# A change to a kernel

A Trainium2 kernel in raw Bass. Each change is traced through the code before it is run; then its result is given, and at the end why.

## The inputs

The reference program's inputs, by name, type and shape:

~~~text
L0_attn_a_x: float32 [1, 2048, 128]
L0_attn_a_w_qkv: float32 [384, 128]
L0_attn_a_w_out: float32 [128, 128]
L0_attn_b_ln_scale: float32 [128]
L0_attn_b_ln_bias: float32 [128]
L0_attn_b_Wq: float32 [128, 1024]
L0_attn_b_Wkv: float32 [128, 512]
L0_attn_b_qn_scale: float32 [64]
L0_attn_b_qn_bias: float32 [64]
L0_attn_b_kn_scale: float32 [64]
L0_attn_b_kn_bias: float32 [64]
L0_attn_b_Wout: float32 [1024, 128]
L0_ffn_Wqkv: float32 [6, 128, 3072]
L0_ffn_q_scale: float32 [6, 64]
L0_ffn_k_scale: float32 [6, 64]
L0_ffn_Wo: float32 [6, 1024, 128]
L0_ffn_ln_g: float32 [6, 128]
L0_ffn_ln_b: float32 [6, 128]
L0_ffn_W1: float32 [6, 128, 682]
L0_ffn_b1: float32 [6, 682]
L0_ffn_W2: float32 [6, 341, 128]
L0_ffn_b2: float32 [6, 128]
~~~

## The kernel

This version passes the check below. Parts that the changes do not touch are left out, as marked.

~~~python
from contextlib import ExitStack
import numpy as np
import concourse.bass as bass
from concourse import mybir
F32 = mybir.dt.float32
F32R = mybir.dt.float32r
BF16 = mybir.dt.bfloat16
ALU = mybir.AluOpType
ACT = mybir.ActivationFunctionType
AX = mybir.AxisListType
S = 2048
D = 128
NCH = S // 128
NB = S // 512
DEPTH = 6
H, DH = 16, 64
# ... lines 17 to 20 left out
AH = 8
START = 1
NEG = -1.0e30
def shape_constants():
# ... lines 25 to 38 left out
    half = np.arange(0, DH, 2, dtype=f)
# ... lines 40 to 46 left out
    scale = base[None, :] ** power[:, None]
# ... lines 48 to 58 left out
    cols = [hi_q * 1.0 - lo_q, lo_q * 1.0, hi_k * 1.0 - lo_k, lo_k * 1.0,
            ((r == 24) | (r == 25)) * 1.0,
            np.where(i < 64, 1.0, -1.0), np.where(i < 64, 0.0, 1.0)]
    parts["rows"] = np.stack(cols, 1).astype(f)
    parts["sum_rows"] = ((i[:, None] // 32 == i[None, :] // 32) & (i[:, None] % 32 == 8)).astype(f)
    at, place = 0, {}
# ... lines 65 to 68 left out
def build(nc, A, out, place, stages=("A", "S0", "B", "S1")):
    n_const = A["shape_constants"].shape[1]
    ctx = ExitStack()
    with ctx:
        def sem(name):
            return ctx.enter_context(nc.semaphore(name))
        def sb(name, shape, dt=F32, at=ctx):
            return at.enter_context(nc.sbuf_tensor(name, shape, dt))
        consts = sb("consts", [128, n_const])
        def const(name):
            a, n = place[name]
            return consts[:, a:a + n]
        ident = const("ident")
        ident_b = sb("ident_b", [128, 128], BF16)
        mask_qk = sb("mask_qk", [128, 128], BF16)
        mask_kq = sb("mask_kq", [128, 128], BF16)
# ... lines 85 to 87 left out
        XM = sb("XM", [128, S])
# ... lines 89 to 91 left out
        normed = sb("normed", [128, S])
# ... lines 93 to 95 left out
        slot = [ctx.enter_context(nc.psum_tensor(f"slot{i}", [128, 1024], F32)) for i in range(4)]
        rows_dram = nc.dram_tensor("rows_dram", (2, 64, 128), F32).ap()
        B_RING = 4
        mem = ExitStack()
        x_nat = sb("x_nat", [128, NCH, D], F32, mem)
        wqkv_nat = sb("wqkv_nat", [128, 3, D], F32, mem)
        wout_nat = sb("wout_nat", [128, D], F32, mem)
        wq_rows = sb("wq_rows", [128, 16, 32], F32, mem)
        wk_rows = sb("wk_rows", [128, 16, 32], F32, mem)
# ... lines 105 to 126 stand in the diff
        mem = ExitStack()
        b_wq = sb("b_wq", [128, INNER], F32, mem)
        b_wkv = sb("b_wkv", [128, 512], F32, mem)
        b_wout = sb("b_wout", [128, 8, D], F32, mem)
        b_wmean = sb("b_wmean", [128, 20], F32, mem)
        b_cols = sb("b_cols", [128, 6], F32, mem)
        z2 = XA[:, 1:S + 1]
# ... lines 134 to 151 left out
        mem = ExitStack()
# ... lines 153 to 187 left out
        names = ("consts_in x_in wa_in setup_pool setup_dve setup_act xm_done "
# ... lines 189 to 194 left out
                 "gate_mm gelu_done hid_done w2_mm f_done stack_in stack_out "
                 "tr_x tr_wo wa_rows a_w a_qk a_round a_scaled a_split a_v a_vsb a_s1 a_max a_comb a_neg a_nt "
                 "a_hi a_lo a_dma a_s a_exp a_pv a_osb a_bc a_inv a_on a_y a_yadd "
# ... lines 198 to 205 stand in the diff
        block = ctx.enter_context(nc.Block())
        def pe_mean(pe, o, src):
            pe.matmul(o[:, 0:512], const("centre128"), src, start=True, stop=True).then_inc(s["ln_mean"], 1)
# ... lines 209 to 262 left out
        def dve_affine(dve, idx, dst, g, bias):
            def finish(b, c, r):
                cols = slice(b * 512, b * 512 + 512)
                dve.tensor_tensor(dst[:, cols], c, r, ALU.mult).then_inc(s["ln_half"], 1)
# ... lines 267 to 270 left out
        def dve_plain(dve, idx, dst):
            def finish(b, c, r):
                dve.tensor_tensor(dst[:, b * 512:b * 512 + 512], c, r, ALU.mult).then_inc(s["ln_half"], 1)
                dve.wait_ge(s["ln_half"], START + idx * NB + b + 1)
                dve.sem_inc(s["ln_done"], 1)
# ... lines 276 to 308 left out
        def sp_stack(sp, call):
# ... lines 310 to 348 left out
            def window_values(g, c):
                par = c % 2
                sp.wait_ge(s["v_sb"], START + g + c + 1)
                sp.sem_inc(s["passed"], 1)
# ... lines 353 to 552 left out
                    pe.sem_inc(s["passed"], 1)
# ... lines 554 to 624 left out
        def act_stack(act, call):
# ... lines 626 to 635 left out
            def step(layer, g, f, k, lo, hi):
# ... lines 637 to 735 left out
                if b is not None:
# ... lines 737 to 739 left out
                    act.activation(normed[:, 0:512], normed[:, 0:512], ACT.Identity, scale=ffn_cols[:, 0:1],
                                   bias=ffn_cols[:, 1:2]).then_inc(s["ln_done"], 1)
# ... lines 742 to 745 left out
        def pool_stack(pool, call):
# ... lines 747 to 752 left out
            def sin_half(i, c, done):
                src = raw[i].rearrange("p (h x d) -> p h x d", h=H, x=2)
# ... lines 755 to 812 left out
        def dve_stack(dve, call):
            n0 = norms_before(call)
            names_of = ("rot_q_cos", "rot_q_sin", "rot_k_cos", "rot_k_sin")
            def heads(a):
# ... lines 817 to 828 left out
            def step(layer, g, f, k, lo, hi):
# ... lines 830 to 883 left out
                if c is not None:
                    dve.wait_ge(s["y_mm"], START + g + c + 1)
                    t0 = (c % NCH) * 128
                    for p, o in ((slice(0, 64), 0), (slice(64, 128), 1)):
                        dve.tensor_tensor(XB[p, t0 + o:t0 + o + 128], XA[p, t0 + o:t0 + o + 128],
                                          slot[2][p, 512:640], ALU.add).then_inc(s["xb_done"], 1)
                b = at.block(7)
                if b is not None:
                    dve.wait_ge(s["ln_bc"], START + n0 + f + b + 1)
                    dve.wait_ge(s["ln_centred"], START + n0 + f + b + 1)
                    dve.wait_ge(s["value_mm"], START + 3 * (f + b))
# ... lines 895 to 900 left out
                if c is not None:
                    dve.wait_ge(s["k_evac"], START + g + c + 1)
                    dve.tensor_reduce(norm2[1][:, :], heads(sq[1][:, :]), AX.X, ALU.add).then_inc(s["ck_done"], 1)
# ... lines 904 to 925 left out
                if b is not None:
                    if b % NB == 0:
                        dve.wait_ge(s["b2_in"], START + 16 * (layer + DEPTH * call + b // NB + 1))
                    dve.wait_ge(s["w2_mm"], START + f + b + 1)
                    t0 = (b % NB) * 512
                    for p, o in ((slice(0, 64), 0), (slice(64, 128), 1)):
                        cols = slice(t0 + o, t0 + o + 512)
                        dve.scalar_tensor_tensor(out=XA[p, cols], in0=slot[3][p, 512:1024], scalar=ffn_cols[p, 2:3],
                                                 in1=XB[p, cols], op0=ALU.add, op1=ALU.add).then_inc(s["f_done"], 1)
# ... lines 935 to 943 left out
                if c is not None:
                    dve.wait_ge(s["xh_done"], START + g + c + 1)
                    dve.tensor_tensor(x_lo[c % 4][:, :], XA[:, c * 128:c * 128 + 128], x_hi[c % 4][:, :].bitcast(F32),
                                      ALU.subtract).then_inc(s["xc_done"], 1)
                c = at.chunk(4)
                if c is not None:
# ... lines 950 to 952 left out
                    dve.tensor_tensor(Os[:, :].rearrange("p (j x d) -> p j x d", x=2, d=DH),
                                      slot[1][:, :].rearrange("p (x j k) -> p j x k", x=2, k=64),
                                      row_inv[:, :].rearrange("p (j x) -> p j x", x=2).unsqueeze(3)
                                      .to_broadcast([128, 8, 2, DH]), ALU.mult).then_inc(s["on_done"], 1)
            def hide(layer, f, b, nth):
                j, a, m = VALUE_TILES[nth]
                if nth == 0 and b % NB == 0:
                    dve.wait_ge(s["value_b_in"], START + 48 * (layer + DEPTH * call + b // NB + 1))
# ... lines 961 to 963 left out
                dve.wait_ge(s["value_mm"], START + 3 * (f + b) + nth + 1)
                dve.scalar_tensor_tensor(out=hidden[0:m, j, :], in0=VALUE[j][0:m, :], scalar=b1[0:m, 0, j:j + 1],
                                         in1=gate[0:m, j, :], op0=ALU.add, op1=ALU.mult).then_inc(s["hid_done"], 1)
            dve.wait_ge(s["stack_in"], START + NB * (call + 1) * 2)
            dve.wait_ge(s["scales_in"], START + 96 * ((DEPTH + 1) * call + 1))
            for i, name in enumerate(names_of):
                dve.tensor_tensor(rot[i][:, :].rearrange("p (c d) -> p c d", d=DH),
                                  const(name).rearrange("p (c d) -> p c d", d=DH),
                                  qk_scales[:, i:i + 1, :].to_broadcast([128, NCH, DH]), ALU.mult)\
                   .then_inc(s["tables_done"], 1)
            read_steps(dve, call, step, 11)
            for b in range(NB):
                dve.wait_ge(s["f_done"], START + 2 * (BLOCKS * (call + 1) - NB + b + 1))
                for p, o in ((slice(0, 64), 0), (slice(64, 128), 1)):
                    dve.tensor_tensor(XM[p, b * 512:b * 512 + 512], XM[p, b * 512:b * 512 + 512],
# ... lines 979 to 988 stand in the diff
            sp.dma_start(wqkv_nat[:, :, :], A["w_qkv"].rearrange("(c p) d -> p c d", p=128)).then_inc(s["wa_in"], 16)
            sp.dma_start(wout_nat[:, :], A["w_out"]).then_inc(s["wa_in"], 16)
# ... lines 991 to 1000 stand in the diff
            for c in range(NCH):
                mm = pe.transpose(slot[c // 8][:, (c % 8) * 128:(c % 8) * 128 + 128], x_nat[:, c, :], ident)
            mm.then_inc(s["tr_x"], 1)
            pe.wait_ge(s["wa_in"], START + 32)
            for c in range(3):
                mm = pe.transpose(slot[2][:, c * 128:(c + 1) * 128], wqkv_nat[:, c, :], ident)
# ... lines 1007 to 1012 left out
        def act_setup(act):
            act.wait_ge(s["tr_x"], START + 1)
            for i in range(2):
                act.activation(XM[:, i * 1024:(i + 1) * 1024], slot[i][:, :], ACT.Copy).then_inc(s["setup_act"], 1)
            act.wait_ge(s["tr_wo"], START + 1)
            act.activation(wout_rows[:, :, :].rearrange("p g n -> p (g n)"), slot[3][:, 0:512], ACT.Copy)\
               .then_inc(s["setup_act"], 1)
        def dve_setup(dve):
# ... lines 1021 to 1027 stand in the diff
            dve.wait_ge(s["setup_dve"], START + 1)
            dve.wait_ge(s["wa_in"], START + 32)
            dve.tensor_copy(wout_pad[:, :, 0:AH], wout_nat[:, :].rearrange("p (h d) -> p h d", d=AH))\
               .then_inc(s["wa_rows"], 1)
            dve.wait_ge(s["consts_in"], START + 16)
            dve.tensor_copy(ident_b[:, :], ident)
            dve.tensor_copy(mask_qk[:, :], const("mask_qk"))
            dve.tensor_copy(mask_kq[:, :], const("mask_kq"))
# ... lines 1036 to 1038 left out
            wt = slot[2][:, 0:384].rearrange("p (c h d) -> p c h d", c=3, d=AH)
            for rep in range(3):
                rows = slice(AH * rep, AH * rep + AH)
                dve.tensor_scalar(wq_rows[:, :, rows], wt[:, 0], AH ** -0.5, None, ALU.mult)
# ... lines 1043 to 1239 stand in the diff
                eng.wait_ge(s["setup_act"], START + 3)
                eng.wait_ge(s["setup_dve"], START + 3)
            else:
# ... lines 1243 to 1249 left out
        def dve_into(dve, call):
            n = ln_into(call)
            xm_ready(dve, call)
            def finish(b, c, r):
# ... lines 1254 to 1258 left out
                dve.sem_inc(s["ln_half"], 1)
                dve.sem_inc(s["ln_done"], 1)
# ... lines 1261 to 1264 left out
        def sp_grouped(sp):
# ... lines 1266 to 1275 left out
            for m in range(PAIRS * NB):
                par, b, side = m // NB % 2, m % NB, m % 2
                sp.wait_ge(s["b_his"], START + m + 1)
                sp.sem_inc(s["passed"], 1)
# ... lines 1280 to 1284 left out
                sp.sem_inc(s["passed"], 1)
# ... lines 1286 to 1333 left out
        def pe_head(pe, head, o):
            kind, i, b = head
# ... lines 1336 to 1359 left out
        def act_head_high(act, head):
            kind, i, b = head
# ... lines 1362 to 1379 left out
                pool.sem_inc(s["passed"], 1)
# ... lines 1381 to 1394 left out
        def dve_head_low(dve, head):
            kind, i, b = head
# ... lines 1397 to 1409 left out
        def pe_max_unit(pe, pair, n, o):
            i, hh, u = n // 4, n // 2 % 2, n % 2
            par, kv = pair % 2, pair // 2 % 2
# ... lines 1413 to 1426 left out
        def pe_beside(pe, p, n):
# ... lines 1428 to 1430 left out
            last = NB * p + w - 1
# ... lines 1432 to 1474 left out
            if k == 14 and v:
                if first:
                    pe.wait_ge(s["ln_half"], norms_to(first))
                kv, half = v
# ... lines 1479 to 1491 left out
        def project(pe, last):
            pe.wait_ge(s["b_on"], START + last + 1)
            pe.wait_ge(s["b_invd"], START + 4 * (last + 1))
            pe.matmul(HEAD, b_wout[:, last // NB, :], Ob[:, :], start=True, stop=True).then_inc(s["b_y"], 1)
        def pe_grouped(pe):
# ... lines 1497 to 1520 left out
            def scores(p, n):
                at = B_UNITS * p + n
                qb, k, par, kv = n // 16, n % 16, p % 2, p // 2 % 2
                if at >= 2:
                    pe.wait_ge(s["b_exp"], START + at - 1)
                if k == 0:
                    pe.wait_ge(s["b_dma"], START + 64 * (NB * p + qb + 1))
                o = slot[n % 2]
                for hh in range(2):
                    pe.matmul(o[:, 512 * hh:512 * hh + 512], KA[kv][:, 128 * k:128 * k + 128],
                              QA[par][hh][:, 512 * qb:512 * qb + 512], start=True, stop=False)
                    mm = pe.matmul(o[:, 512 * hh:512 * hh + 512], KB[kv][:, 128 * k:128 * k + 128],
                                   QB[par][hh][:, 512 * qb:512 * qb + 512], start=False, stop=True)
                mm.then_inc(s["b_s"], 1)
            def values(at):
                p, window, k = at // B_UNITS, at // 16, at % 16
                if at % B_UNITS == 0:
                    pe.wait_ge(s["b_vsb"], START + 2 * (p // 2 + 1))
                pe.wait_ge(s["b_exp"], START + at + 1)
                if k == 0:
                    pe.wait_ge(s["b_rnd"], START + window)
                for hh in range(2):
                    mm = pe.matmul(slot[3][64 * hh:64 * hh + 64, 0:512], Vb[p // 2 % 2][:, k, :],
                                   Pb[:, at % B_RING, 512 * hh:512 * hh + 512], start=(k == 0), stop=(k == 15),
                                   skip_group_check=True)
                mm.then_inc(s["b_pv"], 1)
            def sums(last):
                pe.wait_ge(s["b_psum"], START + 15 * (last + 1))
                pe.wait_ge(s["b_yadd"], START + last)
                pe.wait_ge(s["ln_half"], norms_before_window(last // NB, last % NB + 1))
                for hh in range(2):
                    mm = pe.matmul(slot[3][64 * hh:64 * hh + 64, 512:1024], ones[:, 0:64],
                                   b_sum[:, last % 2, 512 * hh:512 * hh + 512], start=True, stop=True,
                                   skip_group_check=True)
                mm.then_inc(s["b_lsum"], 1)
# ... lines 1556 to 1577 left out
        def act_beside(act, p, n, before):
# ... lines 1579 to 1591 left out
            if before and k == 14 and v:
                kv, half = v
# ... lines 1594 to 1598 left out
        def act_grouped(act):
# ... lines 1600 to 1611 left out
            def take_output(last):
                act.wait_ge(s["b_pv"], START + 16 * (last + 1))
                act.wait_ge(s["b_on"], START + last)
                act.activation(Oc[:, :], slot[3][:, 0:512], ACT.Copy).then_inc(s["b_rnd"], 1)
# ... lines 1616 to 1637 left out
                pool.sem_inc(s["passed"], 1)
# ... lines 1639 to 1643 left out
            pool.sem_inc(s["passed"], 1)
# ... lines 1645 to 1668 left out
        def dve_combine(dve, m):
            rows = slice(8 * (m % NB), 8 * (m % NB) + 8)
            dve.wait_ge(s["b_max"], START + 16 * (m + 1))
            dve.tensor_tensor(b_nmax[:, rows].rearrange("p (h i) -> p i h", h=2),
                              b_pmax[:, rows, 0].rearrange("p (i h) -> p i h", h=2),
                              b_pmax[:, rows, 1].rearrange("p (i h) -> p i h", h=2), ALU.max).then_inc(s["b_comb"], 1)
        def dve_beside(dve, p, n, before):
            k, w = n % 16, n // 16
            first, second = heads_beside(p, w)
            m, last = maxima_before(p, w), NB * p + w - 1
# ... lines 1679 to 1710 left out
        def invert(dve, last, j):
            if j == 0:
                dve.wait_ge(s["b_lsum"], START + last + 1)
            cols = slice(128 * j, 128 * j + 128)
            dve.reciprocal(b_inv[:, cols], slot[3][:, 512 + 128 * j:640 + 128 * j]).then_inc(s["b_invd"], 1)
        def scale(dve, last):
            dve.wait_ge(s["b_rnd"], START + last + 1)
            dve.wait_ge(s["b_invd"], START + 4 * (last + 1))
            dve.wait_ge(s["b_y"], START + last)
            dve.tensor_tensor(Ob[:, :], Oc[:, :], b_inv[:, :], ALU.mult).then_inc(s["b_on"], 1)
        def add(dve, last):
            dve.wait_ge(s["b_y"], START + last + 1)
            cols = block_columns(last % NB)
            dve.tensor_tensor(XM[:, cols], XM[:, cols], HEAD, ALU.add).then_inc(s["b_yadd"], 1)
# ... lines 1725 to 1773 left out
        def final_ready(eng):
# ... lines 1775 to 1780 left out
            else:
                eng.wait_ge(s["a_yadd"], START + 16)
# ... lines 1783 to 1801 left out
        def start_counts(eng, which):
            for name in names[which::5]:
                eng.sem_inc(s[name], START)
        @block.sync
        def _(sp):
# ... lines 1807 to 1820 left out
        def _(pool):
# ... lines 1822 to 1834 left out
        def _(act):
            start_counts(act, 2)
            act_setup(act)
# ... lines 1838 to 1844 stand in the diff
            if "B" in stages:
                act_grouped(act)
            if "S1" in stages:
# ... lines 1848 to 1852 left out
        def _(dve):
# ... lines 1854 to 1866 left out
        def _(pe):
# ... lines 1868 to 1902 left out
~~~

## The check

Each version is built for the chip and then run in the instruction-level simulator with its race detector on. The run must end, and the outputs must be finite and agree with the reference within bounds. A version can fail by a data race, a semaphore race, a deadlock, NaN or inf, wrong values, a read of memory that it has not written, or a refusal by the build. The simulator fills memory that was never written with NaN and refuses most reads of bytes that still belong to an earlier tile. The race detector takes semaphore waits and drains, with what follows from them, as order. Queue order serves between TensorE's matmuls and transposes, except in the row-tile case below; on another engine it does not order a compute instruction's write after an earlier compute instruction's read, whatever the distance. It also counts as data races, when nothing orders them, two engines on one PSUM bank and 32-partition quadrant, reads included; two matmuls from different row tiles of one tiling mode into one bank and quadrant; and two Pool instructions in which different Q7 cores both read or both write the same 16 partitions, the cores being counted from each operand's start partition. A wait on an engine's compute instruction covers its earlier compute instructions. Most reads of SBUF or PSUM bytes last written under another tensor's name are refused, padding included.

## Change 1, to the kernel above

~~~diff
--- before.py
+++ after.py
@@ -105,22 +105,18 @@
         wv_cols = sb("wv_cols", [128, D], F32, mem)
         wout_pad = sb("wout_pad", [128, 16, 32], F32, mem)
         wout_rows = sb("wout_rows", [128, 4, D], F32, mem)
-        gq_w = sb("gq_w", [128, D], F32, mem)
-        gk_w = sb("gk_w", [128, D], F32, mem)
-        gv_w = sb("gv_w", [128, 32], F32, mem)
-        go_w = sb("go_w", [128, D], F32, mem)
         rounded = sb("rounded", [128, 2, 1024], F32R, mem)
         scaled = sb("scaled", [128, 2, 1024], F32, mem)
-        QT = sb("QT", [128, S], F32R, mem)
-        KT = sb("KT", [128, S], F32R, mem)
-        V4 = sb("V4", [128, NCH, 4, 32], F32, mem)
-        part_max = sb("part_max", [128, 64, 2], F32, mem)
-        neg_max = sb("neg_max", [128, 128], F32, mem)
-        neg_hi = sb("neg_hi", [64, 128], F32R, mem)
-        neg_lo = sb("neg_lo", [64, 128], F32R, mem)
+        QT = [sb(f"QT{i}", [128, S], F32R, mem) for i in range(2)]
+        KT = [sb(f"KT{i}", [128, S], F32R, mem) for i in range(2)]
+        V4 = [sb(f"V4{i}", [128, NCH, 4, 32], F32, mem) for i in range(2)]
+        part_max = sb("part_max", [128, NCH, 4, 4], F32, mem)
+        neg_max = sb("neg_max", [128, 64], F32, mem)
+        neg_hi = sb("neg_hi", [16, 128], F32R, mem)
+        neg_lo = sb("neg_lo", [16, 128], F32R, mem)
         Pa = sb("Pa", [128, 4, 1024], F32, mem)
         Oa = sb("Oa", [128, 512], F32, mem)
-        sum_inv = sb("sum_inv", [128, 512], F32, mem)
+        sum_inv = sb("sum_inv", [128, 16], F32, mem)
         On = sb("On", [128, 512], F32, mem)
         out_nat = sb("out_nat", [128, NCH, D], F32, mem)
         mem.close()
@@ -198,8 +194,9 @@
                  "wb_in wsum_done wmean_done wcen_done wk_done wq_done wv_done wo_done b_rnd b_qhi b_qlo b_khi b_klo b_kcur b_v b_vsb "
                  "b_s1 b_max b_comb b_neg b_nt b_his b_los b_dma b_s a_rows b_rows passed b_psum b_lsum "
                  "b_exp b_pv b_invd b_on b_y b_yadd b_ones b_zero tr_out out_sb out_done "
-                 "wk_raw_in w2_in gate_b_in value_b_in ln_cols_in b2_in value_mm").split()
+                 "wk_raw_in w2_in gate_b_in value_b_in ln_cols_in b2_in value_mm a_ispread").split()
         s = {n: sem(n) for n in names}
+        SETUP_POOL = 6
         LN_A, LN_S0 = 0, int("A" in stages)
         LN_B = LN_S0 + (1 + DEPTH) * ("S0" in stages)
         LN_S1 = LN_B + 2 + 4 * 3
@@ -979,10 +976,29 @@
                                       XA[p, b * 512 + o:b * 512 + o + 512], ALU.add).then_inc(s["xm_done"], 1)
         A_PE_ROWS = 24
         XM0 = 8 * ("S0" in stages)
-        QB_UNITS = [4 * q + 4 for q in range(NB)]
-        A_UNITS = sum(QB_UNITS)
-        A_TILES = [(i, u) for i in range(NCH) for u in range(1 + (i >= 8))]
-        PER_HEAD = len(A_TILES)
+        A_GROUPS = 4
+        A_UNITS = [(qb, k) for qb in range(NB) for k in range(4 * qb + 4)]
+        A_ALL = [(g, n) for g in range(A_GROUPS) for n in range(len(A_UNITS))]
+        A_PAIRS = [("qk", 0), ("v",)]
+        for b_ in range(NB):
+            if b_:
+                A_PAIRS.append(("qk", b_))
+            A_PAIRS += [("max", i, u, hp) for i in range(4 * b_, 4 * b_ + 4) for u in range(b_ + 1) for hp in range(2)]
+        A_TILES = 2 * sum(pair[0] == "max" for pair in A_PAIRS)
+        A_TURN = {11: 0, 17: 1, 29: 2}
+        A_TURN_ALONE = {14: 0, 31: 1, 56: 2}
+        def pairs_beside(n, half):
+            at, of = 2 * n + half, 2 * len(A_UNITS)
+            return range(-(-len(A_PAIRS) * at // of), -(-len(A_PAIRS) * (at + 1) // of))
+        def tiles_before(g, j):
+            return A_TILES * g + 2 * sum(pair[0] == "max" for pair in A_PAIRS[:j])
+        def turn_beside(g, n):
+            if n == 9:
+                return NB * g + NB - 1
+            return NB * (g + 1) + A_TURN[n] if n in A_TURN and g + 1 < A_GROUPS else None
+        def turns_done(g, n):
+            return max((m for gg, x in A_ALL if (gg, x) <= (g, n) for m in (turn_beside(gg, x),) if m is not None),
+                       default=NB - 2) + 1
         def sp_setup(sp):
             sp.dma_start(consts[:, :], A["shape_constants"]).then_inc(s["consts_in"], 16)
             sp.dma_start(x_nat[:, :, :], A["x"][0].rearrange("(c p) d -> p c d", p=128)).then_inc(s["x_in"], 16)
@@ -991,10 +1007,12 @@
         def pool_setup(pool):
             pool.memset(minus_half[:, :], -0.5).then_inc(s["setup_pool"], 1)
             pool.memset(ones[:, :], 1.0).then_inc(s["setup_pool"], 1)
-            pool.memset(V4[:, :, :, :], 0.0).then_inc(s["setup_pool"], 1)
-            pool.wait_ge(s["setup_pool"], START + 3)
-            pool.memset(V4[:, :, :, 8:9], 1.0).then_inc(s["setup_pool"], 1)
+            for i in range(2):
+                pool.memset(V4[i][:, :, :, :], 0.0).then_inc(s["setup_pool"], 1)
             pool.wait_ge(s["setup_pool"], START + 4)
+            for i in range(2):
+                pool.memset(V4[i][:, :, :, 8:9], 1.0).then_inc(s["setup_pool"], 1)
+            pool.wait_ge(s["setup_pool"], START + SETUP_POOL)
         def pe_setup(pe):
             pe.wait_ge(s["consts_in"], START + 16)
             pe.wait_ge(s["x_in"], START + 16)
@@ -1021,7 +1039,6 @@
             dve.memset(wq_rows[:, :, :], 0.0)
             dve.memset(wk_rows[:, :, :], 0.0)
             dve.memset(wout_pad[:, :, :], 0.0)
-            dve.memset(part_max[:, :, :], -3.0e38)
             dve.memset(neg_max[:, :], 0.0)
             dve.memset(XA[64:128, 0:1], 0.0)
             dve.memset(XB[64:128, 0:1], 0.0).then_inc(s["setup_dve"], 1)
@@ -1043,197 +1060,281 @@
                 dve.tensor_copy(wk_rows[:, :, rows], wt[:, 1])
             dve.tensor_copy(wv_cols[:, :], slot[2][:, 256:384]).then_inc(s["setup_dve"], 1)
         def sp_first(sp):
-            with sp.Fori(0, 4) as g:
-                sp.wait_ge(s["a_hi"], START + g + 1)
+            for m in range(NB * A_GROUPS):
+                par, b, side = m // NB % 2, m % NB, m % 2
+                sp.wait_ge(s["a_hi"], START + m + 1)
                 sp.sem_inc(s["passed"], 1)
-                sp.wait_ge(s["a_lo"], START + g + 1)
+                sp.wait_ge(s["a_lo"], START + m + 1)
                 for j, src in enumerate((neg_hi, neg_lo)):
-                    sp.dma_start(rows_dram[j], src[:, :].bitcast(F32)).then_inc(s["a_rows"], 16)
-                sp.wait_ge(s["a_rows"], START + 32 * (g + 1))
+                    sp.dma_start(rows_dram[j, 16 * side:16 * side + 16, :], src[:, :].bitcast(F32))\
+                      .then_inc(s["a_rows"], 16)
+                sp.wait_ge(s["a_rows"], START + 32 * (m + 1))
+                sp.sem_inc(s["passed"], 1)
+                sp.wait_ge(s["a_dma"], START + 128 * m)
                 for hh in range(4):
                     for j in range(2):
                         r = 32 * hh + A_PE_ROWS + j
-                        sp.dma_start(QT[r:r + 1, :].bitcast(F32),
-                                     rows_dram[j:j + 1, 16 * hh:16 * hh + 16, :].rearrange("a i t -> a (i t)"))\
-                          .then_inc(s["a_dma"], 16)
+                        sp.dma_start(QT[par][r:r + 1, 512 * b:512 * b + 512].bitcast(F32),
+                                     rows_dram[j:j + 1, 16 * side + 4 * hh:16 * side + 4 * hh + 4, :]
+                                     .rearrange("a i t -> a (i t)")).then_inc(s["a_dma"], 16)
+        def pe_pair(pe, g, j):
+            kind, par = A_PAIRS[j][0], g % 2
+            last_g, last_j = (g, j - 1) if j else (g - 1, len(A_PAIRS) - 1)
+            last = A_PAIRS[last_j]
+            if kind == "max":
+                _, i, u, hp = A_PAIRS[j]
+                if last[0] != "max":
+                    pe.wait_ge(s["a_split"], START + NB * g + i // 4 + 1)
+                width = min(512, 128 * (i + 1) - 512 * u)
+                for e in range(2):
+                    if last[0] == "max":
+                        pe.wait_ge(s["a_max"], START + tiles_before(g, j) - 1 + e)
+                    elif last[0] == "v":
+                        pe.wait_ge(s["a_vsb"], START + g + 1)
+                    rows = slice(32 * (2 * hp + e), 32 * (2 * hp + e) + A_PE_ROWS)
+                    mm = pe.matmul(slot[2][:, 512 * e:512 * e + width], QT[par][rows, 128 * i:128 * i + 128],
+                                   KT[par][rows, 512 * u:512 * u + width], start=True, stop=True)
+                    if u < i // 4:
+                        mm.then_inc(s["a_s1"], 1)
+                if u == i // 4:
+                    for e in range(2):
+                        pe.matmul(slot[2][:, 512 * e + width - 128:512 * e + width], ident_b[:, :], mask_qk[:, :],
+                                  start=False, stop=True, skip_group_check=True).then_inc(s["a_s1"], 1)
+            else:
+                if last_g >= 0:
+                    if last[0] == "max":
+                        pe.wait_ge(s["a_max"], START + tiles_before(g, j))
+                    else:
+                        pe.wait_ge(s["a_split"], START + NB * g + 1)
+                if kind == "qk":
+                    cols = slice(512 * A_PAIRS[j][1], 512 * A_PAIRS[j][1] + 512)
+                    for e, w in enumerate((wq_rows, wk_rows)):
+                        mm = pe.matmul(slot[2][:, 512 * e:512 * e + 512],
+                                       w[:, 4 * g:4 * g + 4, :].rearrange("p h r -> p (h r)"), normed[:, cols],
+                                       start=True, stop=True)
+                    mm.then_inc(s["a_qk"], 1)
+                else:
+                    for k in range(NCH):
+                        mm = pe.matmul(slot[2][:, 32 * k:32 * k + 32], normed[:, k * 128:k * 128 + 128],
+                                       wv_cols[:, 32 * g:32 * g + 32], start=True, stop=True)
+                    mm.then_inc(s["a_v"], 1)
+        def pe_turn(pe, m):
+            pe.wait_ge(s["a_comb"], START + m + 1)
+            pe.transpose(slot[3][0:16, 512:640], neg_max[:, 16 * (m % NB):16 * (m % NB) + 16], ident)\
+              .then_inc(s["a_nt"], 1)
         def pe_first(pe):
             pe_norm(pe, LN_A, lambda b: XM[:, b * 512:b * 512 + 512],
                     lambda b: (pe.wait_ge(s["setup_act"], START + 3), pe.wait_ge(s["setup_dve"], START + 3),
-                               pe.wait_ge(s["setup_pool"], START + 4)))
+                               pe.wait_ge(s["setup_pool"], START + SETUP_POOL)))
             pe.wait_ge(s["ln_done"], START + NB)
-            with pe.Fori(0, 4) as g:
-                pe.wait_ge(s["a_w"], START + g + 1)
-                for b in range(NB):
-                    if b == 3:
-                        pe.wait_ge(s["a_yadd"], START + 4 * g)
-                    for i, w in enumerate((gq_w, gk_w)):
-                        mm = pe.matmul(slot[b][:, i * 512:(i + 1) * 512], w[:, :], normed[:, b * 512:b * 512 + 512],
-                                       start=True, stop=True)
-                    mm.then_inc(s["a_qk"], 1)
-                pe.wait_ge(s["a_split"], START + 4 * g + 1)
-                for k in range(NCH):
-                    mm = pe.matmul(slot[0][:, 32 * k:32 * k + 32], normed[:, k * 128:k * 128 + 128], gv_w[:, :],
+            for j in range(len(A_PAIRS)):
+                if j in A_TURN_ALONE:
+                    if A_TURN_ALONE[j]:
+                        pe.wait_ge(s["a_lo"], START + A_TURN_ALONE[j])
+                    pe_turn(pe, A_TURN_ALONE[j])
+                pe_pair(pe, 0, j)
+            def scores(at, half):
+                g, n = A_ALL[at]
+                qb, k = A_UNITS[n]
+                c0, par = max(0, 128 * (k - 4 * qb)), g % 2
+                if at:
+                    pe.wait_ge(s["a_exp"], START + 2 * at + half - 1)
+                if k == 0 and half == 0:
+                    pe.wait_ge(s["a_dma"], START + 128 * (NB * g + qb + 1))
+                o = slot[half]
+                for e in range(2):
+                    hh = 2 * half + e
+                    rows = slice(32 * hh, 32 * hh + A_PE_ROWS + 2)
+                    mm = pe.matmul(o[:, 512 * e + c0:512 * e + 512], KT[par][rows, 128 * k:128 * k + 128],
+                                   QT[par][rows, 512 * qb + c0:512 * qb + 512], start=True, stop=True)
+                if k >= 4 * qb:
+                    for e in range(2):
+                        mm = pe.matmul(o[:, 512 * e + c0:512 * e + c0 + 128], ident_b[:, :], mask_kq[:, :],
+                                       start=False, stop=True, skip_group_check=True)
+                mm.then_inc(s["a_s"], 1)
+            def values(at):
+                g, n = A_ALL[at]
+                qb, k = A_UNITS[n]
+                c0 = max(0, 128 * (k - 4 * qb))
+                if n == 0:
+                    pe.wait_ge(s["a_vsb"], START + g + 1)
+                pe.wait_ge(s["a_exp"], START + 2 * at + 2)
+                if k == 0:
+                    pe.wait_ge(s["a_osb"], START + NB * g + qb)
+                for hh in range(4):
+                    mm = pe.matmul(slot[3][32 * hh:32 * hh + 32, c0:512], V4[g % 2][:, k, hh, :],
+                                   Pa[:, (2 * at + hh // 2) % 4, 512 * (hh % 2) + c0:512 * (hh % 2) + 512],
+                                   start=(k == 0), stop=(k >= 4 * qb), skip_group_check=True)
+                mm.then_inc(s["a_pv"], 1)
+            def sums(last):
+                pe.wait_ge(s["a_osb"], START + last + 1)
+                pe.wait_ge(s["a_yadd"], START + last)
+                heads = const("sum_rows").rearrange("p (h r) -> p h r", r=32)[:, :, 0]
+                for c in range(4):
+                    mm = pe.matmul(slot[3][:, 512 + 4 * c:516 + 4 * c], Oa[:, 128 * c:128 * c + 128], heads,
                                    start=True, stop=True)
-                mm.then_inc(s["a_v"], 1)
-                pe.wait_ge(s["a_vsb"], START + g + 1)
-                pe.wait_ge(s["a_split"], START + 4 * g + 4)
-                n = 0
-                for hh in range(4):
-                    rows = slice(32 * hh, 32 * hh + A_PE_ROWS)
-                    for i, u in A_TILES:
-                        if n >= 4:
-                            pe.wait_ge(s["a_max"], START + 4 * PER_HEAD * g + n - 3)
-                        width = min(1024, 128 * (i + 1) - 1024 * u)
-                        last = 128 * (i + 1) - 1024 * u <= 1024
-                        for a in range(0, width, 512):
-                            m = min(512, width - a)
-                            diag = last and a + m == width
-                            mm = pe.matmul(slot[n % 4][:, a:a + m], QT[rows, 128 * i:128 * i + 128],
-                                           KT[rows, 1024 * u + a:1024 * u + a + m], start=True, stop=True)
-                            if diag:
-                                mm = pe.matmul(slot[n % 4][:, width - 128:width], ident_b[:, :], mask_qk[:, :],
-                                               start=False, stop=True, skip_group_check=True)
-                        mm.then_inc(s["a_s1"], 1)
-                        n += 1
-                pe.wait_ge(s["a_neg"], START + g + 1)
-                pe.transpose(slot[0][:, 0:128], neg_max[:, :], ident).then_inc(s["a_nt"], 1)
-                pe.wait_ge(s["a_dma"], START + 128 * (g + 1))
-                units = [(qb, k) for qb in range(NB) for k in range(QB_UNITS[qb])]
-                def scores(n):
-                    qb, k = units[n]
-                    c0 = max(0, 128 * (k - 4 * qb))
-                    for half in range(2):
-                        h2 = 2 * n + half
-                        if h2 >= 3:
-                            pe.wait_ge(s["a_exp"], START + 2 * A_UNITS * g + h2 - 2)
-                        for e in range(2):
-                            hh = 2 * half + e
-                            rows = slice(32 * hh, 32 * hh + A_PE_ROWS + 2)
-                            diag = k >= 4 * qb
-                            o = slot[h2 % 3]
-                            mm = pe.matmul(o[:, 512 * e + c0:512 * e + 512], KT[rows, 128 * k:128 * k + 128],
-                                           QT[rows, 512 * qb + c0:512 * qb + 512], start=True, stop=True)
-                            if diag:
-                                mm = pe.matmul(o[:, 512 * e + c0:512 * e + c0 + 128], ident_b[:, :], mask_kq[:, :],
-                                               start=False, stop=True, skip_group_check=True)
-                        mm.then_inc(s["a_s"], 1)
-                def values(n):
-                    qb, k = units[n]
-                    c0 = max(0, 128 * (k - 4 * qb))
-                    pe.wait_ge(s["a_exp"], START + 2 * A_UNITS * g + 2 * n + 2)
-                    if k == 0:
-                        pe.wait_ge(s["a_osb"], START + 4 * g + qb)
+                mm.then_inc(s["a_bc"], 1)
+            def spread(last):
+                pe.wait_ge(s["a_inv"], START + last + 1)
+                for c in range(4):
                     for hh in range(4):
-                        mm = pe.matmul(slot[3][32 * hh:32 * hh + 32, c0:512], V4[:, k, hh, :],
-                                       Pa[:, (2 * n + hh // 2) % 4, 512 * (hh % 2) + c0:512 * (hh % 2) + 512],
-                                       start=(k == 0), stop=(k >= 4 * qb), skip_group_check=True)
-                    mm.then_inc(s["a_pv"], 1)
-                def sums(qb):
-                    pe.wait_ge(s["a_osb"], START + 4 * g + qb + 1)
-                    pe.wait_ge(s["a_yadd"], START + 4 * g + qb)
-                    pe.matmul(slot[3][:, 512:1024], const("sum_rows"), Oa[:, :], start=True, stop=True)\
-                      .then_inc(s["a_bc"], 1)
-                def project(qb):
-                    pe.wait_ge(s["a_on"], START + 4 * g + qb + 1)
-                    pe.matmul(slot[3][:, 512:1024], go_w[:, :], On[:, :], start=True, stop=True)\
-                      .then_inc(s["a_y"], 1)
-                scores(0)
-                for n, (qb, k) in enumerate(units):
-                    if n + 1 < len(units):
-                        scores(n + 1)
-                    values(n)
-                    if qb >= 1 and k == 1:
-                        sums(qb - 1)
-                    if qb >= 1 and k == 5:
-                        project(qb - 1)
-                sums(NB - 1)
-                project(NB - 1)
+                        at = 4 * c + hh
+                        mm = pe.matmul(slot[3][32 * hh:32 * hh + 32, 512 + 128 * c:640 + 128 * c],
+                                       sum_inv[:, at:at + 1].to_broadcast([128, 32]), ident, start=True, stop=True)
+                mm.then_inc(s["a_ispread"], 1)
+            def project(last):
+                pe.wait_ge(s["a_on"], START + last + 1)
+                pe.matmul(slot[3][:, 512:1024], wout_rows[:, last // NB, :], On[:, :], start=True, stop=True)\
+                  .then_inc(s["a_y"], 1)
+            scores(0, 0)
+            scores(0, 1)
+            for at, (g, n) in enumerate(A_ALL):
+                qb, k = A_UNITS[n]
+                last, turned = NB * g + qb - 1, turn_beside(g, n)
+                for half in range(2):
+                    if at + 1 < len(A_ALL):
+                        scores(at + 1, half)
+                    if half:
+                        values(at)
+                        if k == 1 and last >= 0:
+                            pe.wait_ge(s["a_lo"], START + turns_done(g, n))
+                            sums(last)
+                        if k == 2 and last >= 0:
+                            spread(last)
+                        if k == 3 and last >= 0:
+                            project(last)
+                        if turned is not None:
+                            pe.wait_ge(s["a_yadd"], START + max(last + 1, 0))
+                            pe.wait_ge(s["a_lo"], START + turned)
+                            pe_turn(pe, turned)
+                    if g + 1 < A_GROUPS:
+                        for j in pairs_beside(n, half):
+                            pe_pair(pe, g + 1, j)
+            sums(NB * A_GROUPS - 1)
+            spread(NB * A_GROUPS - 1)
+            project(NB * A_GROUPS - 1)
+        def act_pair(act, g, j):
+            kind = A_PAIRS[j][0]
+            if kind == "qk":
+                b = A_PAIRS[j][1]
+                m = NB * g + b
+                act.wait_ge(s["a_qk"], START + m + 1)
+                act.wait_ge(s["a_split"], START + max(m - 1, 0))
+                act.activation(rounded[:, b % 2, :], slot[2][:, :], ACT.Copy).then_inc(s["a_round"], 1)
+                act.wait_ge(s["a_round"], START + m + 1)
+                act.activation(scaled[:, b % 2, 0:512], rounded[:, b % 2, 0:512].bitcast(F32), ACT.Copy,
+                               scale=const("rows")[:, 0:1])
+                act.activation(scaled[:, b % 2, 512:1024], rounded[:, b % 2, 512:1024].bitcast(F32),
+                               ACT.Identity, scale=const("rows")[:, 2:3], bias=const("rows")[:, 4:5])\
+                   .then_inc(s["a_scaled"], 1)
+            if kind == "v":
+                act.wait_ge(s["a_v"], START + g + 1)
+                act.activation(V4[g % 2][:, :, :, 0:AH].rearrange("p k h d -> p (k h) d"),
+                               slot[2][:, 0:512].rearrange("p (x d) -> p x d", d=AH), ACT.Copy)\
+                   .then_inc(s["a_vsb"], 1)
+        def act_turn(act, m):
+            act.wait_ge(s["a_nt"], START + m + 1)
+            act.wait_ge(s["a_rows"], START + 32 * m)
+            act.activation(neg_hi[:, :], slot[3][0:16, 512:640], ACT.Copy, scale=-1.0).then_inc(s["a_hi"], 1)
         def act_first(act):
-            act.wait_ge(s["setup_pool"], START + 4)
+            act.wait_ge(s["setup_pool"], START + SETUP_POOL)
             act_norm(act, LN_A)
-            with act.Fori(0, 4) as g:
-                for b in range(NB):
-                    act.wait_ge(s["a_qk"], START + 4 * g + b + 1)
-                    act.activation(rounded[:, b % 2, :], slot[b][:, :], ACT.Copy).then_inc(s["a_round"], 1)
-                    act.wait_ge(s["a_round"], START + 4 * g + b + 1)
-                    act.wait_ge(s["a_split"], START + 4 * g + (b - 1 if b >= 2 else 0))
-                    act.activation(scaled[:, b % 2, 0:512], rounded[:, b % 2, 0:512].bitcast(F32), ACT.Copy,
-                                   scale=const("rows")[:, 0:1])
-                    act.activation(scaled[:, b % 2, 512:1024], rounded[:, b % 2, 512:1024].bitcast(F32),
-                                   ACT.Identity, scale=const("rows")[:, 2:3], bias=const("rows")[:, 4:5])\
-                       .then_inc(s["a_scaled"], 1)
-                act.wait_ge(s["a_v"], START + g + 1)
-                act.wait_ge(s["a_pv"], START + A_UNITS * g)
-                act.activation(V4[:, :, :, 0:AH].rearrange("p k h d -> p (k h) d"),
-                               slot[0][:, 0:512].rearrange("p (x d) -> p x d", d=AH), ACT.Copy)\
-                   .then_inc(s["a_vsb"], 1)
-                act.wait_ge(s["a_nt"], START + g + 1)
-                act.wait_ge(s["a_dma"], START + 128 * g)
-                act.activation(neg_hi[:, :], slot[0][0:64, 0:128], ACT.Copy).then_inc(s["a_hi"], 1)
-                units = [(qb, k) for qb in range(NB) for k in range(QB_UNITS[qb])]
-                def take_output(qb):
-                    act.wait_ge(s["a_pv"], START + A_UNITS * g + sum(QB_UNITS[:qb + 1]))
-                    act.wait_ge(s["a_on"], START + 4 * g + qb)
-                    act.activation(Oa[:, :], slot[3][:, 0:512], ACT.Copy).then_inc(s["a_osb"], 1)
-                for n, (qb, k) in enumerate(units):
-                    c0 = max(0, 128 * (k - 4 * qb))
-                    for half in range(2):
-                        h2 = 2 * n + half
-                        act.wait_ge(s["a_s"], START + 2 * A_UNITS * g + h2 + 1)
-                        if n >= 2:
-                            act.wait_ge(s["a_pv"], START + A_UNITS * g + n - 1)
-                        act.activation(Pa[:, h2 % 4, :].rearrange("p (e q) -> p e q", e=2)[:, :, c0:512],
-                                       slot[h2 % 3][:, :].rearrange("p (e q) -> p e q", e=2)[:, :, c0:512],
-                                       ACT.Exp).then_inc(s["a_exp"], 1)
-                    if qb >= 1 and k == 0:
-                        take_output(qb - 1)
-                take_output(NB - 1)
+            for j in range(len(A_PAIRS)):
+                if j in A_TURN_ALONE:
+                    act_turn(act, A_TURN_ALONE[j])
+                act_pair(act, 0, j)
+            def take_output(last):
+                act.wait_ge(s["a_pv"], START + len(A_UNITS) * (last // NB) + sum(4 * q + 4 for q in range(last % NB + 1)))
+                act.wait_ge(s["a_on"], START + last)
+                act.activation(Oa[:, :], slot[3][:, 0:512], ACT.Copy).then_inc(s["a_osb"], 1)
+            for at, (g, n) in enumerate(A_ALL):
+                qb, k = A_UNITS[n]
+                c0 = max(0, 128 * (k - 4 * qb))
+                for half in range(2):
+                    act.wait_ge(s["a_s"], START + 2 * at + half + 1)
+                    if at >= 2:
+                        act.wait_ge(s["a_pv"], START + at - 1)
+                    act.activation(Pa[:, (2 * at + half) % 4, :].rearrange("p (e q) -> p e q", e=2)[:, :, c0:512],
+                                   slot[half][:, :].rearrange("p (e q) -> p e q", e=2)[:, :, c0:512],
+                                   ACT.Exp).then_inc(s["a_exp"], 1)
+                    if half:
+                        if k == 0 and at:
+                            take_output(NB * g + qb - 1)
+                        if turn_beside(g, n) is not None:
+                            act_turn(act, turn_beside(g, n))
+                    if g + 1 < A_GROUPS:
+                        for j in pairs_beside(n, half):
+                            act_pair(act, g + 1, j)
+            take_output(NB * A_GROUPS - 1)
+        def dve_pair(dve, g, j):
+            kind, par = A_PAIRS[j][0], g % 2
+            if kind == "qk":
+                b = A_PAIRS[j][1]
+                cols = slice(b * 512, b * 512 + 512)
+                dve.wait_ge(s["a_scaled"], START + NB * g + b + 1)
+                dve.scalar_tensor_tensor(out=QT[par][:, cols], in0=slot[2][:, 0:512], scalar=const("rows")[:, 1:2],
+                                         in1=scaled[:, b % 2, 0:512], op0=ALU.mult, op1=ALU.add)
+                dve.scalar_tensor_tensor(out=KT[par][:, cols], in0=slot[2][:, 512:1024],
+                                         scalar=const("rows")[:, 3:4], in1=scaled[:, b % 2, 512:1024],
+                                         op0=ALU.mult, op1=ALU.add).then_inc(s["a_split"], 1)
+            if kind == "max":
+                _, i, u, hp = A_PAIRS[j]
+                width = min(512, 128 * (i + 1) - 512 * u)
+                for e in range(2):
+                    dve.wait_ge(s["a_s1"], START + tiles_before(g, j) + e + 1)
+                    dve.tensor_reduce(part_max[:, i, 2 * hp + e, u:u + 1], slot[2][:, 512 * e:512 * e + width],
+                                      AX.X, ALU.max).then_inc(s["a_max"], 1)
+        def dve_block_maxima(dve, m):
+            b = m % NB
+            ends = max(j for j, pair in enumerate(A_PAIRS) if pair[0] == "max" and pair[1] // 4 == b) + 1
+            dve.wait_ge(s["a_max"], START + tiles_before(m // NB, ends))
+            dve.tensor_reduce(neg_max[:, 16 * b:16 * b + 16].rearrange("p (h i) -> p i h", h=4),
+                              part_max[:, 4 * b:4 * b + 4, :, 0:b + 1], AX.X, ALU.max).then_inc(s["a_comb"], 1)
+        def dve_turn(dve, m):
+            dve.wait_ge(s["a_hi"], START + m + 1)
+            dve.scalar_tensor_tensor(out=neg_lo[:, :], in0=slot[3][0:16, 512:640], scalar=-1.0,
+                                     in1=neg_hi[:, :].bitcast(F32), op0=ALU.mult, op1=ALU.subtract)\
+               .then_inc(s["a_lo"], 1)
         def dve_first(dve):
             dve.wait_ge(s["setup_act"], START + 2)
             dve_norm(dve, LN_A, 1e-5, dve_plain(dve, LN_A, normed))
             dve.wait_ge(s["setup_act"], START + 3)
             dve.wait_ge(s["setup_dve"], START + 3)
-            with dve.Fori(0, 4) as g:
-                dve.wait_ge(s["a_y"], START + 4 * g)
-                dve.tensor_copy(gq_w[:, :], wq_rows[:, :, :].rearrange("p h r -> p (h r)")[:, bass.ds(g * 128, 128)])
-                dve.tensor_copy(gk_w[:, :], wk_rows[:, :, :].rearrange("p h r -> p (h r)")[:, bass.ds(g * 128, 128)])
-                dve.tensor_copy(gv_w[:, :], wv_cols[:, bass.ds(g * 32, 32)])
-                dve.tensor_copy(go_w[:, :], wout_rows[:, :, :].rearrange("p g n -> p (g n)")[:, bass.ds(g * 128, 128)])\
-                   .then_inc(s["a_w"], 1)
-                for b in range(NB):
-                    dve.wait_ge(s["a_scaled"], START + 4 * g + b + 1)
-                    cols = slice(b * 512, b * 512 + 512)
-                    dve.scalar_tensor_tensor(out=QT[:, cols], in0=slot[b][:, 0:512], scalar=const("rows")[:, 1:2],
-                                             in1=scaled[:, b % 2, 0:512], op0=ALU.mult, op1=ALU.add)
-                    dve.scalar_tensor_tensor(out=KT[:, cols], in0=slot[b][:, 512:1024], scalar=const("rows")[:, 3:4],
-                                             in1=scaled[:, b % 2, 512:1024], op0=ALU.mult, op1=ALU.add)\
-                       .then_inc(s["a_split"], 1)
-                n = 0
-                for hh in range(4):
-                    for i, u in A_TILES:
-                        width = min(1024, 128 * (i + 1) - 1024 * u)
-                        dve.wait_ge(s["a_s1"], START + 4 * PER_HEAD * g + n + 1)
-                        dve.tensor_reduce(part_max[:, 16 * hh + i, u:u + 1], slot[n % 4][:, 0:width], AX.X, ALU.max)\
-                           .then_inc(s["a_max"], 1)
-                        n += 1
-                dve.wait_ge(s["a_max"], START + 4 * PER_HEAD * (g + 1))
-                dve.wait_ge(s["a_nt"], START + g)
-                dve.tensor_tensor(neg_max[:, 0:64], part_max[:, :, 0], part_max[:, :, 1], ALU.max)\
-                   .then_inc(s["a_comb"], 1)
-                dve.wait_ge(s["a_comb"], START + g + 1)
-                dve.tensor_scalar(neg_max[:, 0:64], neg_max[:, 0:64], -1.0, None, ALU.mult).then_inc(s["a_neg"], 1)
-                dve.wait_ge(s["a_hi"], START + g + 1)
-                dve.tensor_tensor(neg_lo[:, :], slot[0][0:64, 0:128], neg_hi[:, :].bitcast(F32), ALU.subtract)\
-                   .then_inc(s["a_lo"], 1)
-                for qb in range(NB):
-                    dve.wait_ge(s["a_bc"], START + 4 * g + qb + 1)
-                    dve.reciprocal(sum_inv[:, :], slot[3][:, 512:1024]).then_inc(s["a_inv"], 1)
-                    dve.wait_ge(s["a_inv"], START + 4 * g + qb + 1)
-                    dve.tensor_tensor(On[:, :], Oa[:, :], sum_inv[:, :], ALU.mult).then_inc(s["a_on"], 1)
-                    dve.wait_ge(s["a_y"], START + 4 * g + qb + 1)
-                    cols = slice(qb * 512, qb * 512 + 512)
-                    dve.tensor_tensor(XM[:, cols], XM[:, cols], slot[3][:, 512:1024], ALU.add)\
-                       .then_inc(s["a_yadd"], 1)
+            for j in range(len(A_PAIRS)):
+                if j in A_TURN_ALONE:
+                    dve_block_maxima(dve, A_TURN_ALONE[j])
+                    dve_turn(dve, A_TURN_ALONE[j])
+                dve_pair(dve, 0, j)
+            def invert(last):
+                dve.wait_ge(s["a_bc"], START + last + 1)
+                dve.reciprocal(sum_inv[:, :], slot[3][:, 512:528]).then_inc(s["a_inv"], 1)
+            def scale(last):
+                dve.wait_ge(s["a_ispread"], START + last + 1)
+                dve.tensor_tensor(On[:, :], Oa[:, :], slot[3][:, 512:1024], ALU.mult).then_inc(s["a_on"], 1)
+            def add(last):
+                dve.wait_ge(s["a_y"], START + last + 1)
+                cols = slice(512 * (last % NB), 512 * (last % NB) + 512)
+                dve.tensor_tensor(XM[:, cols], XM[:, cols], slot[3][:, 512:1024], ALU.add).then_inc(s["a_yadd"], 1)
+            for at, (g, n) in enumerate(A_ALL):
+                qb, k = A_UNITS[n]
+                last, turned = NB * g + qb - 1, turn_beside(g, n)
+                for half in range(2):
+                    if half:
+                        if k == 1 and last >= 0:
+                            invert(last)
+                        if k == 2 and last >= 0:
+                            scale(last)
+                        if k == 3 and last >= 0:
+                            add(last)
+                        if turned is not None:
+                            dve_block_maxima(dve, turned)
+                            dve_turn(dve, turned)
+                    if g + 1 < A_GROUPS:
+                        for j in pairs_beside(n, half):
+                            dve_pair(dve, g + 1, j)
+            invert(NB * A_GROUPS - 1)
+            scale(NB * A_GROUPS - 1)
+            add(NB * A_GROUPS - 1)
         def xm_ready(eng, call):
             if call == 0:
                 eng.wait_ge(s["a_yadd"], START + (16 if "A" in stages else 0))
@@ -1838,7 +1939,7 @@
             if "A" in stages:
                 act_first(act)
             if "S0" in stages:
-                act.wait_ge(s["setup_pool"], START + 4)
+                act.wait_ge(s["setup_pool"], START + SETUP_POOL)
                 act_norm(act, LN_S0)
                 act.wait_ge(s["stack_out"], START + 1)
                 act_stack(act, 0)
~~~

### Trace

1. Inventory.
 - Allocation: the `g*_w` tiles go. `QT`, `KT`, `V4` become pairs; `part_max` is [128,16,4,4], `neg_max` [128,64], `neg_hi`/`neg_lo` [16,128], `sum_inv` [128,16].
 - Semaphore `a_ispread` is added, with `SETUP_POOL = 6`.
 - Schedule tables: `A_UNITS`, `A_PAIRS`, the turn tables and helpers.
 - `pool_setup` does four V4 memsets; the `part_max` memset is dropped.
 - `sp_first` runs 16 turns through DRAM halves.
 - PE, ACT and DVE: the next group's pairs in `slot[2]`, scores in `slot[0..1]`, values in bank 6; turn, sums, spread and project in bank 7.
 - The S0 entry waits `SETUP_POOL`.

2. Setup. Pool increments: `minus_half`, `ones`, two zero memsets = 4, then a wait for START+4, two ones memsets = 6. ACT and PE wait START+6 before touching V4. Columns 9..31 stay zero and column 8 is one in both buffers. Closed.

3. Table sizes. Pairs: 2+8 = 10 for block 0, then 17, 25, 33, so 85, of which 80 are max and `A_TILES` is 160. Block ends are j = 10, 27, 52, 85. Units: 40. `pairs_beside(0,0)` gives range(0,2), the last call ends at 85, and the ceilings abut, so no pair is lost.

4. Is each block finished before its turn? Alone, turns sit at j = 14, 31, 56, past 10, 27, 52. Beside: at n=11 half 0 pairs reach ceil(85·23/80)=25 > 10; at n=17, 38 > 27; at n=29, 63 > 52. Turn 3 is at n=9 of the group itself, after all 85. Turn order is 0,1,2, then 3,4,5,6, then 7, ascending, matching SP's `m`. Dropping the memset is safe: `dve_block_maxima` reads `0:b+1`, and all u ≤ b were written for those i.

5. `slot[2]` handover. A max pair waits `tiles_before - 1 + e`: for e=0 the previous pair's bank-4 reduction, for e=1 its bank-5 one. The first max pair follows "v" and waits `a_split` and `a_vsb`. "v" waits `a_split` NB*g+1, and that split follows ACT's `a_round` and `a_scaled`. "qk" waits all prior `a_max`. In diagonal pairs the two increments come from the masks in e order, so DVE's `+ e + 1` matches. Heads in different row tiles go to different banks, and the reuse of one bank by another row tile is behind an `a_max` wait. No PSUM conflict here.

6. Double buffers. Could group g+2's DVE write to `QT[par]` overtake group g's scores? It waits `a_scaled`, from `a_qk`, a PE matmul issued after every group g score and value. The Trainium skill (TensorE) says matmuls complete in program order. V4 likewise through `a_v`. DMA rows 24 and 25 are not touched by the 24-row max matmuls; scores wait `a_dma` 128(m+1), and SP's issue follows `a_lo`, after the split. Closed.

7. SP turn. `a_rows` rises 32 per turn and `a_dma` 8×16=128. SP waits `a_dma` START+128*m before issuing more, so only one turn's DMAs are in flight and the counts cannot be met by mixed increments; the skill's DMA page warns of two in-flight DMAs sharing a semaphore, and here every wait takes the full sum. DRAM half m%2 is rewritten only after turn m-1 saw 128(m-1), covering turn m-2's reads. ACT rewrites `neg_hi` after `a_rows` 32m, which covers `neg_lo` too, since DVE follows `a_hi`. Row order: `neg_max` is (h i), and SP picks `4*hh`..+4 into 512 columns. Signs: hi = -max rounded, lo = -max - hi.

8. `neg_max` and `part_max` reuse. DVE's next write to the same block follows `dve_turn`'s `a_hi` wait, which follows `a_nt` and `a_comb`, so both the PE read and its own earlier read are ordered.

9. Bank 7. Sums run at n=1,5,13,25, spread at 2,6,14,26, project at 3,7,15,27, turns at 9,11,17,29: never one n. Sums wait `a_yadd` last and `a_lo` turns_done (3 at (0,5); 5 at (0,13)). Spread waits `a_inv`, after DVE read 512:528; project waits `a_on`; a turn waits `a_yadd` last+1 (at n=9, 4g+1, added at n=7) and `a_lo`. Each read ends before the next write.

10. Arithmetic of the new normaliser. `heads[p,h]` is 1 at p=32h+8, so sums gives out[q,h], the denominator of query 128c+q. The spread is sum_inv broadcast to 32 columns, transposed times ident: each row of head hh holds inv[q,4c+hh]. Shapes are 128x32 by 128x128 at partitions 32hh. `On` rows 9..31 are 0·inv = 0. DVE `scale` takes one PSUM input. `sum_inv` is rewritten after `scale` waited `a_ispread`; `On` after `add` waited `a_y`; `Oa` after ACT's `a_on` wait, whose chain includes the sums.

11. Scores and Pa. `scores(at+1, half)` waits 2at+half+1, exactly exp(at, half). exp at ≥ 2 waits `a_pv` at-1, so values(at-2) has released the slot. `rounded`/`scaled` reuse waits `a_split` m-1, covering pair m-2, and through it ACT's own earlier read.

12. Is there a wait cycle? At n=11 half 1: PE does scores, values (exp 2at+2, issued on ACT before its turn), then the turn; ACT does both exps then the turn; DVE does the maxima then the turn. At n=4: ACT takes output after both exps, and PE's values wait `a_osb`. At (g,0) half 0 the qk and "v" pairs run in the same order on all three. Turn 3 at n=9 precedes scores of unit 24, issued at n=23. No cycle in these.

13. Space. The stage grows by about 22 KiB (QT 8, KT 8, V4 8, less small tiles) to about 113 KiB. The full total cannot be formed, nor can the entry waits of `sp_stack` be seen, since those lines are left out. Final consumers wait `a_yadd` 16, which `add` still reaches.

14. Forecast. No printed line gives a fault. The riskiest new access is the sharing of bank 7 by turns and normaliser; `a_lo` START+turns_done and the `a_yadd` wait before `pe_turn` close it. The residue is the unseen memory overlap with later stages. A pass is expected.

Verdict before the run: it passes the check (chance of passing: 80 in 100).

### Result

The version passed the check. It also gave the right result on a Trainium2 chip.

## Why change 1 passed

A near version deadlocked:

~~~text
DeadlockException: Deadlock detected!
simulate(): machine quiescent with 59 timeline(s) still parked — deadlock:
  core 0 I-17961: parked on SemWait { wait: SyncWait { sync_type: semaphore, id: 218, ant_name: Some("b_max"), wait_mode: sem_ge_imm, wait_value: Some(17), wait_reg: None }, receive_overhead_ns: 7 }
  core 0 I-29013: parked on SemWait { wait: SyncWait { sync_type: semaphore, id: 186, ant_name: Some("a_comb"), wait_mode: sem_ge_imm, wait_value: Some(2), wait_reg: None }, receive_overhead_ns: 29 }
[cut]
~~~

From that version to this one:

~~~diff
--- before.py
+++ after.py
@@ -1285,5 +1285,5 @@
                     dve.tensor_reduce(part_max[:, i, 2 * hp + e, u:u + 1], slot[2][:, 512 * e:512 * e + width],
                                       AX.X, ALU.max).then_inc(s["a_max"], 1)
-        def dve_combine(dve, m):
+        def dve_block_maxima(dve, m):
             b = m % NB
             ends = max(j for j, pair in enumerate(A_PAIRS) if pair[0] == "max" and pair[1] // 4 == b) + 1
@@ -1303,5 +1303,5 @@
             for j in range(len(A_PAIRS)):
                 if j in A_TURN_ALONE:
-                    dve_combine(dve, A_TURN_ALONE[j])
+                    dve_block_maxima(dve, A_TURN_ALONE[j])
                     dve_turn(dve, A_TURN_ALONE[j])
                 dve_pair(dve, 0, j)
@@ -1328,5 +1328,5 @@
                             add(last)
                         if turned is not None:
-                            dve_combine(dve, turned)
+                            dve_block_maxima(dve, turned)
                             dve_turn(dve, turned)
                     if g + 1 < A_GROUPS:
~~~

Helpers defined directly in `build` share one Python scope, and a call looks its name up when it runs. The rule that decides the case is Python scoping, read from the code; no skill page enters.

The kernel already has stage B's `def dve_combine(dve, m):`, which waits `dve.wait_ge(s["b_max"], START + 16 * (m + 1))`. The near version gave stage A's helper the same name. The later definition rebinds it before the block bodies run, so `dve_first` calls stage B's helper. For turn 0 it waits for 1 + 16 = 17, exactly the message's `b_max` value 17. Stage B's maxima come later, so that wait is never met. `a_comb` is not incremented by stage A, and PE's `pe_turn(pe, 0)` stays parked at START + 0 + 1 = 2, the message's second line. That I-17961 is DVE's wait and I-29013 PE's is likely; the message names no engine.

In this version `def dve_block_maxima(dve, m):` and its two calls are distinct, so stage A reaches its own `a_max` wait and `a_comb` increment. The new `scale`, `add`, `invert` and `project` also repeat stage B names, but they are nested in `dve_first` or `pe_first` and only shadow them there.

The trace in hindsight. The forecast was right. Steps 5, 7, 9 and 11 decided it, closing the handover of `slot[2]`, the turn's DMA counts, bank 7 and the score slots; their recounted numbers hold.

Step 12 followed the waits for cycles but took each call to reach stage A's own helper. No step compared the new `build`-level names with stage B's, which is where the near version broke.

One false value, step 13: "grows by about 22 KiB". The tiles add 24576 bytes and lose 3392 net, so 21184 bytes, 20.7 KiB; the stage total of about 113 KiB is right.

Step 7's "only one turn's DMAs are in flight" holds for each semaphore, not for both together: SP issues turn m's row writes before it waits for turn m-1's `a_dma`. The alternating DRAM halves cover that overlap, so the step's conclusion stands.

Step 13's open doubts, total space and the left-out entry waits, are settled by the pass for this build and check.

To carry over. When a change adds helper functions to one large build function, compare each new name with every other definition at that scope, later ones too: a repeat silently redirects earlier callers, here to another stage's semaphores.
